# Fetching the sixteenth row of a second near tile by loaded addresses, with the work shared between the SP and ACT queues

A Trainium2 kernel in raw Bass, reviewed for correctness before it was run.

## The reference

~~~python
import numpy as np
import jax
import jax.numpy as jnp
def _softmax(x, axis=-1):
    return jax.nn.softmax(x, axis=axis)
def _gelu(x):
    return jax.nn.gelu(x, approximate=True)
def _silu(x):
    return jax.nn.silu(x)
def _sigmoid(x):
    return jax.nn.sigmoid(x)
def _layernorm(x, axis=-1, eps=1e-05):
    m = jnp.mean(x, axis=axis, keepdims=True)
    v = jnp.var(x, axis=axis, keepdims=True)
    return (x - m) / jnp.sqrt(v + eps)
def _scatter_add(tgt, idx, src, axis=0):
    return tgt.at[idx].add(src)
def _segment_sum(src, seg, n):
    return jax.ops.segment_sum(src, seg, n)
kernel_name = 'mk_adj_ffn_d1_adj_r2_6849b8'
def setup_inputs(seed: int=0):
    np.random.seed(seed)
    _w = jnp.asarray
    def _rec_inputs():
        import jax
        import jax.numpy as jnp
        _gk = jax.random.key(seed)
        x = -0.0002928 + 1 * jax.random.normal(jax.random.fold_in(_gk, 1), (8, 1024, 128), jnp.float32)
        _a = jax.random.bernoulli(jax.random.fold_in(_gk, 2), 0.0078125, (1024, 1024))
        _a = jnp.logical_or(_a, jnp.swapaxes(_a, -1, -2))
        _a = jnp.logical_or(_a, jnp.eye(1024, dtype=bool))
        adj = _a.astype(jnp.int32)
        return (x, adj)
    x, adj = _rec_inputs()
    def _L0_gnn_setup():
        import jax, jax.numpy as jnp
        import numpy as np
        ALPHA = 0.2
        key = jax.random.key(seed)
        k1, k2, k3, k4 = jax.random.split(key, 4)
        B, N, Din, Dout = (8, 1024, 128, 128)
        h = jax.random.normal(k1, (B, N, Din), dtype=jnp.float32)
        adj = jax.random.randint(k2, (N, N), 0, 2, dtype=jnp.int32)
        w_bound = float(np.sqrt(6.0 / (Din + Dout)))
        a_bound = float(np.sqrt(6.0 / (2 * Dout + 1)))
        W = jax.random.uniform(k3, (Din, Dout), dtype=jnp.float32, minval=-w_bound, maxval=w_bound)
        a = jax.random.uniform(k4, (2 * Dout, 1), dtype=jnp.float32, minval=-a_bound, maxval=a_bound)
        return {'h': h, 'adj': adj, 'W': W, 'a': a}
    _L0_gnn_all = _L0_gnn_setup()
    _L0_gnn_in = {k: v for k, v in _L0_gnn_all.items() if k in ('W', 'a')}
    del _L0_gnn_all
    def _L0_ffn_setup():
        import jax, jax.numpy as jnp
        import numpy as np
        DIM = 128
        HEADS = 8
        NUM_KEYS = 128
        NUM_KV = NUM_KEYS ** 2
        PK_TOPK = 16
        FINAL_TOPK = 16
        DIM_KEY = DIM // 2
        P = 2
        def _pk(x, Wq_pk, pk_keys):
            b, n, _ = x.shape
            q = (x @ Wq_pk).reshape(b, n, P, HEADS, DIM_KEY).transpose(2, 0, 1, 3, 4)
            sim = jnp.einsum('pbnhd,pkhd->pbnhk', q, pk_keys)
            scores, idx = jax.lax.top_k(sim, PK_TOPK)
            idx0 = idx[0]
            idx1 = idx[1] * NUM_KEYS
            index = (idx0[..., :, None] + idx1[..., None, :]).reshape(b, n, HEADS, PK_TOPK * PK_TOPK)
            score = (scores[0][..., :, None] + scores[1][..., None, :]).reshape(b, n, HEADS, PK_TOPK * PK_TOPK)
            final_scores, pk_idx = jax.lax.top_k(score, FINAL_TOPK)
            final_indices = jnp.take_along_axis(index, pk_idx, axis=-1)
            final_scores = jax.nn.softmax(final_scores, axis=-1)
            return (final_scores, final_indices)
        key = jax.random.key(seed)
        ks = jax.random.split(key, 7)
        b, n = (2, 512)
        std = 0.02
        x = jax.random.normal(ks[0], (b, n, DIM), dtype=jnp.float32)
        Wq_pk = jax.random.normal(ks[1], (DIM, P * HEADS * DIM_KEY), dtype=jnp.float32) * std
        pk_keys = jax.random.normal(ks[2], (P, NUM_KEYS, HEADS, DIM_KEY), dtype=jnp.float32) * std
        Wq = jax.random.normal(ks[3], (DIM, HEADS * DIM), dtype=jnp.float32) * std
        keys_table = jax.random.normal(ks[4], (NUM_KV * HEADS, DIM), dtype=jnp.float32) * std
        values_table = jax.random.normal(ks[5], (NUM_KV * HEADS, DIM), dtype=jnp.float32) * std
        Wo = jax.random.normal(ks[6], (DIM * HEADS, DIM), dtype=jnp.float32) * std
        return {'x': x, 'Wq_pk': Wq_pk, 'pk_keys': pk_keys, 'Wq': Wq, 'keys_table': keys_table, 'values_table': values_table, 'Wo': Wo}
    _L0_ffn_all = _L0_ffn_setup()
    _L0_ffn_in = {k: v for k, v in _L0_ffn_all.items() if k in ('Wq_pk', 'pk_keys', 'Wq', 'keys_table', 'values_table', 'Wo')}
    del _L0_ffn_all
    return {'x': x, 'adj': adj, 'L0_gnn_W': _L0_gnn_in['W'], 'L0_gnn_a': _L0_gnn_in['a'], 'L0_ffn_Wq_pk': _L0_ffn_in['Wq_pk'], 'L0_ffn_pk_keys': _L0_ffn_in['pk_keys'], 'L0_ffn_Wq': _L0_ffn_in['Wq'], 'L0_ffn_keys_table': _L0_ffn_in['keys_table'], 'L0_ffn_values_table': _L0_ffn_in['values_table'], 'L0_ffn_Wo': _L0_ffn_in['Wo']}
def reference(x, adj, L0_gnn_W, L0_gnn_a, L0_ffn_Wq_pk, L0_ffn_pk_keys, L0_ffn_Wq, L0_ffn_keys_table, L0_ffn_values_table, L0_ffn_Wo):
    import jax
    import jax.numpy as jnp
    def _L0_gnn_ref(h, adj, W, a):
        import jax, jax.numpy as jnp
        import numpy as np
        ALPHA = 0.2
        Wh = jnp.matmul(h, W)
        D = W.shape[1]
        e_src = jnp.matmul(Wh, a[:D])
        e_dst = jnp.matmul(Wh, a[D:])
        e = e_src + jnp.swapaxes(e_dst, 1, 2)
        e = jnp.where(e > 0, e, ALPHA * e)
        mask = (adj > 0)[None, :, :]
        e = jnp.where(mask, e, -jnp.inf)
        alpha_w = jax.nn.softmax(e, axis=-1)
        h_prime = jnp.matmul(alpha_w, Wh)
        return jax.nn.elu(h_prime)
    def _L0_ffn_ref(x, Wq_pk, pk_keys, Wq, keys_table, values_table, Wo):
        import jax, jax.numpy as jnp
        import numpy as np
        DIM = 128
        HEADS = 8
        NUM_KEYS = 128
        NUM_KV = NUM_KEYS ** 2
        PK_TOPK = 16
        FINAL_TOPK = 16
        DIM_KEY = DIM // 2
        P = 2
        def _pk(x, Wq_pk, pk_keys):
            b, n, _ = x.shape
            q = (x @ Wq_pk).reshape(b, n, P, HEADS, DIM_KEY).transpose(2, 0, 1, 3, 4)
            sim = jnp.einsum('pbnhd,pkhd->pbnhk', q, pk_keys)
            scores, idx = jax.lax.top_k(sim, PK_TOPK)
            idx0 = idx[0]
            idx1 = idx[1] * NUM_KEYS
            index = (idx0[..., :, None] + idx1[..., None, :]).reshape(b, n, HEADS, PK_TOPK * PK_TOPK)
            score = (scores[0][..., :, None] + scores[1][..., None, :]).reshape(b, n, HEADS, PK_TOPK * PK_TOPK)
            final_scores, pk_idx = jax.lax.top_k(score, FINAL_TOPK)
            final_indices = jnp.take_along_axis(index, pk_idx, axis=-1)
            final_scores = jax.nn.softmax(final_scores, axis=-1)
            return (final_scores, final_indices)
        b, n, d = x.shape
        q = (x @ Wq).reshape(b, n, HEADS, DIM) * DIM ** (-0.5)
        kv_scores, indices = _pk(x, Wq_pk, pk_keys)
        offsets = jnp.arange(HEADS, dtype=indices.dtype) * NUM_KV
        ind = indices + offsets[None, None, :, None]
        k = jnp.einsum('bnhk,bnhkd->bnhd', kv_scores, keys_table[ind])
        v = jnp.einsum('bnhk,bnhkd->bnhd', kv_scores, values_table[ind])
        sim = jnp.einsum('bihd,bjhd->bhij', q, k)
        neg = -jnp.finfo(sim.dtype).max
        causal = jnp.tril(jnp.ones((n, n), dtype=bool))
        sim = jnp.where(causal, sim, neg)
        attn = jax.nn.softmax(sim, axis=-1)
        out = jnp.einsum('bhij,bjhd->bhid', attn, v)
        out = out.transpose(0, 2, 1, 3).reshape(b, n, HEADS * DIM)
        return out @ Wo
    x = x + _L0_gnn_ref(_layernorm(x, axis=-1), adj, L0_gnn_W, L0_gnn_a)
    x = x + _L0_ffn_ref(_layernorm(x, axis=-1), L0_ffn_Wq_pk, L0_ffn_pk_keys, L0_ffn_Wq, L0_ffn_keys_table, L0_ffn_values_table, L0_ffn_Wo)
    return x
_drawn_inputs = setup_inputs
def setup_inputs(seed=0):
    import zlib
    import numpy as np
    out = dict(_drawn_inputs(seed))
    spreads = {}
    factors = {'L0_ffn_Wq_pk': 8.0,
     'L0_ffn_pk_keys': 8.0,
     'L0_ffn_Wq': 64.0,
     'L0_ffn_keys_table': 64.0,
     'L0_ffn_values_table': 8.0,
     'L0_ffn_Wo': 8.0}
    for name, (base, spread) in spreads.items():
        noise = np.random.default_rng([zlib.crc32(name.encode()), seed]).standard_normal(out[name].shape)
        drawn = base * np.exp(spread * noise) if base else spread * noise
        out[name] = jnp.asarray(drawn.astype(out[name].dtype))
    for name, factor in factors.items():
        out[name] = (out[name] * factor).astype(out[name].dtype)
    return out
~~~

## The kernel before

This version passed the check below.

Parts that the change does not touch are left out, as marked.

~~~python
from contextlib import ExitStack
import concourse.bass as bass
from concourse import mybir
ALU = mybir.AluOpType
ACT = mybir.ActivationFunctionType
F32 = mybir.dt.float32
BF16 = mybir.dt.bfloat16
I32 = mybir.dt.int32
U32 = mybir.dt.uint32
U8 = mybir.dt.uint8
AX_X = mybir.AxisListType.X
P = 128
BATCH = 8
N = 1024
TILES = N // P
HEADS = 8
DK = 64
TOPK = 16
NUM_KV = P * P
KV = 2 * P
KV_BYTES = 4 * KV
RING = 4
UNITS = TILES
PE_ROWS = 8
EPS = 1e-5
ALPHA = 0.2
EDGE = 256
LEAD = 2
SUMMED = UNITS - LEAD
FAR = (3, 7)
NEAR = 0
NEAR_ROWS = (0, 20, 20, 20, 20, 16, 16, 16)
SETS = FAR + (NEAR,)
FAR_ROW = TOPK - 1
LOADED = 32
BIG = 1e30
TAKEN = -3e38
STAIRS = [(0, 1, 16), (1, 1, 8), (2, 2, 5), (4, 4, 3), (8, 8, 1)]
CAND = sum(i * j for _, i, j in STAIRS)
def gat_and_product_key_attention(nc, x, adj, W, WT, a, WqpkT, keysT, Wq, table, Wo, out):
    with ExitStack() as ctx:
        def sb(name, shape, dt=F32):
            return ctx.enter_context(nc.sbuf_tensor(name, shape, dt))
        def bank(name, shape):
            return ctx.enter_context(nc.psum_tensor(name, shape, F32))
        def sem(name):
            return ctx.enter_context(nc.semaphore(name))
        ident = sb("ident", [P, P])
        causal = sb("causal", [P, P])
        rank_u = sb("rank_u", [P, CAND], U32)
        rank = sb("rank", [P, CAND])
        head_row = sb("head_row", [P, HEADS])
        mask = sb("mask", [P, TILES, N])
        w_ext = sb("w_ext", [P, P + 1])
        w_t = sb("w_t", [P, P])
        a_sb = sb("a_sb", [P, 2])
        a_ext = sb("a_ext", [P, P + 1])
        w_dst = sb("w_dst", [P, P])
        pk = sb("pk", [P, HEADS, 2, P])
        wq = sb("wq", [P, HEADS, P])
        wo = sb("wo", [P, HEADS, P])
        wq_cur = sb("wq_cur", [P, P])
        xin = sb("xin", [P, TILES, P])
        hn = sb("hn", [P, N])
        hnT = sb("hnT", [P, N])
        wh = sb("wh", [P, TILES, P + 1])
        dst = sb("dst", [P, N])
        edge = sb("edge", [P, N])
        row = sb("row", [P, 16])
        stat = sb("stat", [P, TILES, 6])
        mv = sb("mv", [P, TILES, 2])
        rstd = sb("rstd", [P, TILES])
# ... lines 73 to 96 left out
        ring = sb("ring", [P, RING, TOPK, KV])
        far = sb("far", [P, len(SETS), KV])
        far_at = sb("far_at", [P, len(SETS)], U32)
        far_row = sb("far_row", [1, len(SETS), P], U32)
        part = sb("part", [P, KV])
        kv = sb("kv", [P, TILES, KV])
        diag = sb("diag", [P, PE_ROWS, P])
# ... lines 104 to 130 left out
        dve_rows_dma = [sem(f"dve_rows_dma{t}") for t in range(UNITS)]
        far_row_dma = [sem(f"far_row_dma{t}") for t in SETS]
        far_dma = [sem(f"far_dma{t}") for t in SETS]
        consts = sem("consts")
        dve_step = sem("dve_step")
# ... lines 136 to 169 left out
        exp_top = sem("exp_top")
        idx_ready = sem("idx_ready")
        wgt_ready = sem("wgt_ready")
        rows_summed = sem("rows_summed")
        diag_ready = sem("diag_ready")
        pw_mm = sem("pw_mm")
# ... lines 176 to 189 left out
        dve_mark = sem("dve_mark")
        table_bytes = table.bitcast(U8).rearrange("r d -> (r d)")
        def gathered(n, t):
            return n * (TOPK - PE_ROWS - (t in SETS)) * 16 + (TOPK - PE_ROWS) * 16
        HALVES = [1 + (t >= 4) for t in range(TILES)]
        HALVES_ALL = sum(HALVES)
        def halves(n, t):
            return n * HALVES_ALL + sum(HALVES[:t])
        wpk_t = ring[0:DK, 0, :, :].rearrange("p a b -> p (a b)")[:, 0:2 * HEADS * P] \
            .rearrange("p (m n) -> p m n", n=P)
        keys_t = ring[0:DK, 1, :, :].rearrange("p a b -> p (a b)")[:, 0:2 * HEADS * P] \
            .rearrange("p (m n) -> p m n", n=P)
        block = ctx.enter_context(nc.Block())
        @block.sync
        def _(sp):
            sp.dma_start(xin[:], x[0].rearrange("(t p) d -> p t d", p=P)).then_inc(x_dma, 16)
            sp.dma_start(w_t[:], WT).then_inc(w_dma, 16)
            sp.dma_start(a_sb[:], a).then_inc(w_dma, 16)
            sp.dma_start(w_ext[:, 0:P], W).then_inc(w_dma, 16)
            sp.dma_start(mask[:].bitcast(I32), adj.rearrange("(t p) n -> p t n", p=P)).then_inc(adj_dma, 16)
            sp.dma_start(wpk_t, WqpkT).then_inc(in_dma, 16)
            sp.dma_start(keys_t, keysT).then_inc(in_dma, 16)
            sp.dma_start(wq[:], Wq.rearrange("p (h n) -> p h n", h=HEADS)).then_inc(in_dma, 16)
            sp.dma_start(wo[:], Wo.rearrange("(h p) n -> p h n", p=P)).then_inc(in_dma, 16)
            def stores(b):
                for t in range(TILES):
                    sp.wait_ge(y_added, b * HEADS * UNITS + (HEADS - 1) * UNITS + t + 1)
                    sp.sem_inc(sp_mark, 1)
                    src = acc[:, bass.ds(b % 2, 1), t * P:(t + 1) * P].rearrange("p o n -> p (o n)")
                    dst_ = out[bass.ds(b, 1), t * P:(t + 1) * P, :].rearrange("o p n -> (o p) n")
                    sp.dma_start(dst_, src).then_inc(out_dma, 16)
            def load(b):
                sp.wait_ge(g_xn, b * TILES)
                sp.sem_inc(sp_mark, 1)
                sp.dma_start(xin[:], x[bass.ds(b, 1)].rearrange("o (t p) d -> (o p) t d", p=P)) \
                    .then_inc(x_dma, 16)
            def far_begin(n, i):
                sp.wait_ge(idx_ready, n * UNITS + SETS[i] + 1)
                sp.sem_inc(sp_mark, 1)
                with nc.allow_non_contiguous_dma(reason="one table address of each token"):
                    sp.dma_start(far_row[0:1, i, :], far_at[:, i:i + 1]).then_inc(far_row_dma[i], 16)
            def far_fetch(n, i):
                sp.wait_ge(far_row_dma[i], n * 16)
                sp.sem_inc(sp_mark, 1)
                if not (isinstance(n, int) and n == 1):
                    sp.wait_ge(rows_summed, (n - 1) * UNITS + SETS[i] + 1)
                    sp.sem_inc(sp_mark, 1)
                for q in range(0, P, LOADED):
                    _, at = nc.values_load_multi_w_load_instructions(
                        far_row[0:1, i, q:q + LOADED], engines=[mybir.EngineType.SP],
                        min_val=0, max_val=(HEADS * NUM_KV - 1) * KV_BYTES,
                        skip_runtime_bounds_check_because="made of two positions below 128 and a head below 8")
                    for j in range(LOADED):
                        sp.dma_start(far[q + j:q + j + 1, i, :].bitcast(U8), table_bytes[bass.ds(at[j], KV_BYTES)]) \
                            .then_inc(far_dma[i], 16)
            last_set = len(FAR) - 1
            def far_sets(n, sets, final=False):
                for i in sets:
                    if i < last_set:
                        far_begin(n, i + 1)
                    elif not final:
                        far_begin(n + 1, 0)
                    far_fetch(n, i)
            def turn(b):
                far_sets((b + 1) * HEADS, range(0, last_set))
                stores(b)
                far_sets((b + 1) * HEADS, range(last_set, last_set + 1))
            load(1)
            far_begin(1, last_set + 1)
            far_begin(1, 0)
            far_fetch(1, last_set + 1)
            with sp.Fori(1, HEADS) as h:
                far_sets(h, range(len(FAR)))
            with sp.Fori(0, BATCH - 2) as b:
                load(b + 2)
                turn(b)
                with sp.Fori(1, HEADS) as h:
                    far_sets((b + 1) * HEADS + h, range(len(FAR)))
            turn(BATCH - 2)
            with sp.Fori(1, HEADS - 1) as h:
                far_sets((BATCH - 1) * HEADS + h, range(len(FAR)))
            far_sets(BATCH * HEADS - 1, range(len(FAR)), True)
            stores(BATCH - 1)
            sp.wait_ge(out_dma, BATCH * TILES * 16)
        @block.gpsimd
        def _(pool):
            nc.gpsimd.memset(ident[:], 0.0).then_inc(consts, 1)
            nc.gpsimd.memset(causal[:], 0.0).then_inc(consts, 1)
            nc.gpsimd.iota(rank_u[:], pattern=[[1, CAND]], base=0, channel_multiplier=0).then_inc(consts, 1)
            for h in range(HEADS):
                nc.gpsimd.memset(head_row[:, h:h + 1], float(h * NUM_KV)).then_inc(consts, 1)
            pool.wait_ge(consts, 3 + HEADS)
            nc.gpsimd.affine_select(out=ident[:], in_=ident[:], compare_op=ALU.not_equal, fill=1.0,
                                    base=0, pattern=[[-1, P]], channel_multiplier=1).then_inc(consts, 1)
            nc.gpsimd.affine_select(out=causal[:], in_=causal[:], compare_op=ALU.is_ge, fill=-BIG,
                                    base=0, pattern=[[-1, P]], channel_multiplier=1).then_inc(consts, 1)
            def gathers(t, first=False):
                for k in range(TOPK if first or t not in SETS else FAR_ROW):
                    pool.indirect_dma_start(
                        out=ring[:, t % RING, k, :], out_offset=None, in_=table,
                        in_offset=bass.IndirectOffsetOnAxis(ap=idx[:, t, k:k + 1], axis=0)) \
                        .then_inc(pe_rows_dma[t] if k < PE_ROWS else dve_rows_dma[t], 16)
            for t in range(UNITS):
                pool.wait_ge(idx_ready, t + 1)
                if t == 0:
                    pool.wait_ge(pk_mm, 4)
                if t >= RING:
                    pool.wait_ge(rows_summed, t - RING + 1)
                gathers(t, True)
            with pool.Fori(1, BATCH * HEADS) as n:
                for t in range(UNITS):
                    pool.wait_ge(idx_ready, n * UNITS + t + 1)
                    pool.wait_ge(rows_summed, n * UNITS + t - RING + 1)
                    pool.sem_inc(pool_mark, 1)
                    gathers(t)
        @block.scalar
        def _(act):
# ... lines 307 to 332 left out
            def graph_keep(bn, it, g):
                act.wait_ge(g_xnT, g + 1)
                act.sem_inc(act_mark, 1)
                nc.scalar.copy(xnT[:, bass.ds(bn % 2, 1), bass.ds(it * P, P)].rearrange("p o n -> p (o n)"),
                               ps_t[:, 1, :]).then_inc(g_xnT_copied, 1)
            def choose_begin(b, a_unit, t):
                if not isinstance(a_unit, int) or a_unit >= 2:
                    act.wait_ge(q_mm, a_unit - 1)
                act.wait_ge(g_xnT_copied, b * TILES + t + 1)
                act.sem_inc(act_mark, 1)
                nc.scalar.copy(xt[:, t % 2, :],
                               xnT[:, bass.ds(b % 2, 1), t * P:(t + 1) * P].rearrange("p o n -> p (o n)")) \
                    .then_inc(xt_copied, 1)
            def choose_query(a_unit, t):
                act.wait_ge(q_mm, a_unit + 1)
                nc.scalar.mul(qT[:, t * P:(t + 1) * P], ps_t[:, 2, :], float(P) ** -0.5).then_inc(q_copied, 1)
            def choose_softmax(a_unit):
                act.wait_ge(top_ready, a_unit + 1)
                nc.scalar.activation(ew[:], top[:], ACT.Exp, bias=ntop[:, 0:1],
                                     accum_out=ewsum[:, 0:1]).then_inc(exp_top, 1)
            def query_weights(h, heads_done):
                act.wait_ge(q_mm, heads_done * UNITS)
                act.sem_inc(act_mark, 1)
                nc.scalar.copy(wq_cur[:], wq[:, bass.ds(h, 1), :].rearrange("p o n -> p (o n)")) \
                    .then_inc(wq_copied, 1)
            def diagonals(n, t):
                act.wait_ge(pw_mm, n * UNITS + t)
                act.wait_ge(wgt_ready, n * UNITS + t + 1)
                for k in range(PE_ROWS):
                    nc.scalar.mul(diag[:, k, :], ident[:], wgt[:, t, k:k + 1]).then_inc(diag_ready, 1)
            def attend_begin(n, t):
                act.wait_ge(k_tp, n * UNITS + t + 1)
                nc.scalar.copy(kT[:, t * P:(t + 1) * P], ps_t[:, 0, :]).then_inc(k_copied, 1)
            def attend_exp(n, t):
                cols = (t + 1) * P
                act.wait_ge(max_ready, n * UNITS + t + 1)
                nc.scalar.activation(prob[:, 0:cols], ps_s[:, 0:cols], ACT.Exp, bias=nmax[:, 0:1],
                                     accum_out=psum_row[:, 0:1]).then_inc(p_exp, 1)
            def attend_turned(n, t):
                cols = (t + 1) * P
                for c in range(HALVES[t]):
                    m = min(512, cols - 512 * c)
                    act.wait_ge(p_tp, halves(n, t) + c + 1)
                    nc.scalar.copy(probT[:, c * 512:c * 512 + m], ps_p[:, c, 0:m]).then_inc(p_copied, 1)
            def attend_out(n, t):
                act.wait_ge(o_mm, n * UNITS + t + 1)
                nc.scalar.copy(oT[:], oT_ps).then_inc(o_copied, 1)
            near = len(FAR)
            def near_begin(n):
                act.wait_ge(idx_ready, n * UNITS + NEAR + 1)
                act.sem_inc(act_mark, 1)
                with nc.allow_non_contiguous_dma(reason="one table address of each token"):
                    act.dma_start(far_row[0:1, near, :], far_at[:, near:near + 1]).then_inc(far_row_dma[near], 16)
            def near_fetch(n, part):
                if NEAR_ROWS[part - 1] == 0:
                    act.wait_ge(far_row_dma[near], n * 16)
                    act.sem_inc(act_mark, 1)
                    act.wait_ge(rows_summed, (n - 1) * UNITS + NEAR + 1)
                    act.sem_inc(act_mark, 1)
                q = sum(NEAR_ROWS[:part])
                _, at = nc.values_load_multi_w_load_instructions(
                    far_row[0:1, near, q:q + NEAR_ROWS[part]], engines=[mybir.EngineType.Activation],
                    min_val=0, max_val=(HEADS * NUM_KV - 1) * KV_BYTES,
                    skip_runtime_bounds_check_because="made of two positions below 128 and a head below 8")
                for j in range(NEAR_ROWS[part]):
                    act.dma_start(far[q + j:q + j + 1, near, :].bitcast(U8), table_bytes[bass.ds(at[j], KV_BYTES)]) \
                        .then_inc(far_dma[near], 16)
            act.wait_ge(aux_mm, 1)
            nc.scalar.copy(w_ext[:, P:P + 1], wh_ps[:, 0:1]).then_inc(aux_copied, 1)
            nc.scalar.copy(w_dst[:], wh_ps[:, 1:P + 1]).then_inc(aux_copied, 1)
            projection(0)
            for g in range(4):
                act.wait_ge(pk_mm, g + 1)
                nc.scalar.copy(pk[:].rearrange("p h s n -> p (h s n)")[:, g * 512:(g + 1) * 512],
                               ps_s[:, g % 2 * 512:(g % 2 + 1) * 512]).then_inc(pk_copied, 1)
            act.wait_ge(in_dma, 4 * 16)
            nc.scalar.copy(wq_cur[:], wq[:, 0, :]).then_inc(wq_copied, 1)
            graph_exp(0)
            graph_copy(0)
            for it in range(TILES):
                if it >= LEAD:
                    diagonals(0, it - LEAD)
                graph_elu(it)
                graph_sqrt(it)
                graph_keep(0, it, it)
                choose_begin(0, it, it)
                choose_query(it, it)
                if it < TILES - 1:
                    graph_exp(it + 1)
                    graph_copy(it + 1)
                choose_softmax(it)
            choose_begin(0, UNITS, 0)
            diagonals(0, SUMMED)
            query_weights(1, 1)
            def head(b, h, n, graph, ahead, first=False):
                if ahead and not first:
                    query_weights((h + 1) % HEADS, n + 1)
                for t in range(UNITS):
                    g = n + TILES
                    behind = (n, t - 1) if t else (n - 1, UNITS - 1)
                    if graph and t == 4:
                        graph_elu(g)
                    if graph and t == 5:
                        graph_sqrt(g)
                    if t or not first:
                        attend_exp(*behind)
                    if graph and t == 6:
                        graph_keep(b + 1, h, g)
                    if ahead and t == 1 and not first:
                        near_begin(n + 1)
                    if ahead:
                        t1 = (t + 1) % UNITS
                        n1 = n + 1 + (t + 1) // UNITS
                        choose_begin(n1 // HEADS if graph else BATCH - 1, n1 * UNITS + t1, t1)
                    if t or not first:
                        attend_turned(*behind)
                    if ahead:
                        choose_softmax((n + 1) * UNITS + t)
                    attend_begin(n, t)
                    if t < UNITS - 1:
                        if not first or t + 1 > SUMMED:
                            diagonals(n, t + 1)
                    elif ahead:
                        diagonals(n + 1, 0)
                    if t or not first:
                        attend_out(*behind)
                    if ahead:
                        choose_query((n + 1) * UNITS + t, t)
                    if graph and t == 1:
                        graph_exp(g)
                    if graph and t == 2:
                        graph_copy(g)
                    if ahead and t >= 1 and not first:
                        near_fetch(n + 1, t)
                if not ahead:
                    attend_exp(n, UNITS - 1)
                    attend_turned(n, UNITS - 1)
                    attend_out(n, UNITS - 1)
            projection(1)
            head(0, 0, 0, True, True, True)
            with act.Fori(1, HEADS) as h:
                head(0, h, h, True, True)
            with act.Fori(1, BATCH - 1) as b:
                projection(b + 1)
                with act.Fori(0, HEADS) as h:
                    head(b, h, b * HEADS + h, True, True)
            last = BATCH - 1
            with act.Fori(0, HEADS - 1) as h:
                head(last, h, last * HEADS + h, False, True)
            head(last, HEADS - 1, BATCH * HEADS - 1, False, False)
        @block.tensor
        def _(pe):
            def projection(bn):
                if not isinstance(bn, int):
                    pe.wait_ge(p_copied, halves((bn - 1) * HEADS, 0) - HALVES[-1])
                elif bn:
                    pe.wait_ge(g_tp_copied, 2 * TILES)
                for c in range(2):
                    pe.wait_ge(hn_ready, TILES * bn + 4 * c + 4)
                    for j in range(4):
                        t = 4 * c + j
                        ins = nc.tensor.transpose(ps_p[:, c, j * P:(j + 1) * P], hn[:, t * P:(t + 1) * P], ident[:])
                    ins.then_inc(hn_tp, 1)
                pe.wait_ge(hnT_copied, 2 * bn + 2)
                if isinstance(bn, int) and bn == 0:
                    pe.wait_ge(aux_copied, 2)
                for t in range(TILES):
                    if t >= 2:
                        pe.wait_ge(wh_copied, TILES * bn + t - 1)
                    nc.tensor.matmul(ps_p[:, t % 2, 0:P + 1], hnT[:, t * P:(t + 1) * P], w_ext[:],
# ... lines 503 to 527 left out
            def similarities(h, a_unit, t):
                pe.wait_ge(xt_copied, a_unit + 1)
                pe.wait_ge(sim_read, a_unit)
                if isinstance(a_unit, int) and a_unit == 0:
                    pe.wait_ge(pk_copied, 4)
                nc.tensor.matmul(ps_sim, xt[:, t % 2, :],
                                 pk[:, bass.ds(h, 1), :, :].rearrange("p o s n -> p (o s n)"),
                                 start=True, stop=True).then_inc(sim_mm, 1)
            def query(a_unit, t):
# ... lines 537 to 541 left out
            def weigh(n, t, graph):
                u = n * UNITS + t
                pe.wait_ge(pe_rows_dma[t], (n + 1) * PE_ROWS * 16)
                pe.wait_ge(diag_ready, (u + 1) * PE_ROWS)
                pe.wait_ge(rows_summed, u)
                if t == 4 and graph:
                    pe.wait_ge(g_neg, n + TILES + 1)
                for k in range(PE_ROWS):
# ... lines 550 to 552 left out
            def turn_keys(n, t):
                u = n * UNITS + t
                pe.wait_ge(rows_summed, u + 1)
                pe.wait_ge(q_copied, min((n + 1) * UNITS + t, BATCH * HEADS * UNITS) if isinstance(n, int)
                           else (n + 1) * UNITS + t)
                if t == 6:
                    pe.wait_ge(g_xnT_copied, graph_rows[0])
                nc.tensor.transpose(ps_t[:, 0, :], kv[:, t, 0:P], ident[:]).then_inc(k_tp, 1)
            def scores(n, t):
                u = n * UNITS + t
                if isinstance(n, int) and u == 0:
                    pe.wait_ge(g_neg, TILES)
                pe.wait_ge(k_copied, u + 1)
# ... lines 566 to 575 left out
            def attend_turn(n, t, graph):
                u = n * UNITS + t
                first_unit = isinstance(u, int) and u == 0
                pe.wait_ge(p_exp, u + 1)
                pe.wait_ge(p_copied, halves(n, t))
                if t == 2 and graph:
                    pe.wait_ge(g_tp_copied, graph_rows[0] * 2)
                if t == UNITS - 1 or first_unit:
                    pe.wait_ge(dst_copied, batch_made[0] * 2)
                for c in range(HALVES[t]):
# ... lines 586 to 597 left out
            def attend_out(h, n, t):
                pe.wait_ge(o_copied, n * UNITS + t + 1)
                nc.tensor.matmul(y_ps, oT[:], wo[:, bass.ds(h, 1), :].rearrange("p o n -> p (o n)"),
                                 start=True, stop=True).then_inc(y_mm, 1)
            graph_rows = [None]
# ... lines 603 to 619 left out
            for it in range(TILES):
# ... lines 621 to 625 left out
                if it < TILES - 1:
                    graph_transposes(it + 1)
                    graph_sum(0, it + 1, ps_s)
            pe.wait_ge(rows_summed, SUMMED)
            similarities(1, UNITS, 0)
            def head(b, h, n, graph, ahead, first=False):
                heads_made[0] = n + 2
                batch_made[0] = b + 2 if graph else BATCH
                graph_rows[0] = n + TILES + 1 if graph else BATCH * TILES
                for t in range(UNITS):
                    behind = (n, t - 1) if t else (n - 1, UNITS - 1)
                    if not first or t >= SUMMED:
                        weigh(n, t, graph)
                    if graph and t == 6:
                        graph_turn(n + TILES, (n + 1) * UNITS + t)
                    if t or not first:
                        attend_turn(*behind, graph)
                    if t == 0 and not first:
                        attend_sum(*behind)
                    turn_keys(n, t)
                    if graph and t == 3:
                        graph_sum(b + 1, n + TILES, wh_ps)
                    if ahead:
                        t1 = (t + 1) % UNITS
                        n1 = n + 1 + (t + 1) // UNITS
# ... lines 651 to 653 left out
                    scores(n, t)
                    if ahead:
                        query((n + 1) * UNITS + t, t)
                    if graph and t == 2:
                        pe.wait_ge(p_copied, halves(n, 2))
                        graph_transposes(n + TILES)
                    if t:
                        attend_out(h, *behind)
                    elif not first:
                        attend_out((h + HEADS - 1) % HEADS, *behind)
                if not ahead:
                    attend_turn(n, UNITS - 1, graph)
                    attend_sum(n, UNITS - 1)
                    attend_out(h, n, UNITS - 1)
            projection(1)
            head(0, 0, 0, True, True, True)
            with pe.Fori(1, HEADS) as h:
                head(0, h, h, True, True)
            with pe.Fori(1, BATCH - 1) as b:
                projection(b + 1)
                with pe.Fori(0, HEADS) as h:
                    head(b, h, b * HEADS + h, True, True)
            last = BATCH - 1
            with pe.Fori(0, HEADS - 1) as h:
                head(last, h, last * HEADS + h, False, True)
            head(last, HEADS - 1, BATCH * HEADS - 1, False, False)
        @block.vector
        def _(dve):
            steps = [0]
            def step(ins):
                steps[0] += 1
                ins.then_inc(dve_step, 1)
                return steps[0]
            def after(count):
                dve.wait_ge(dve_step, count)
# ... lines 689 to 708 left out
            def graph_edges(bn, it, g):
                src = wh[:, bass.ds(it, 1), P:P + 1].rearrange("p o n -> p (o n)")
                m = mask[:, bass.ds(it, 1), :].rearrange("p o n -> p (o n)")
                dve.wait_ge(dst_copied, 2 * bn + 2)
                dve.wait_ge(g_exp, g)
# ... lines 714 to 730 left out
            def graph_elu(it, g, place):
# ... lines 732 to 737 left out
                nc.vector.tensor_scalar(hneg[:], hp[:], 0.0, None, ALU.min).then_inc(g_neg, 1)
                xrow = xin[:, bass.ds(it, 1), :].rearrange("p o n -> p (o n)")
                c = step(nc.vector.scalar_tensor_tensor(out=x1[:], in0=hp[:], scalar=0.0, in1=xrow,
                                                        op0=ALU.max, op1=ALU.add))
                after(c)
            def graph_out(bn, it, g, first):
                dve.wait_ge(g_elu, g + 1)
                c = step(nc.vector.scalar_tensor_tensor(out=x1[:], in0=hneg[:], scalar=-1.0, in1=x1[:],
                                                        op0=ALU.add, op1=ALU.add))
                after(c)
                c = step(nc.vector.bn_stats(gstat[:], x1[:]))
                if not first:
                    dve.wait_ge(out_dma, 16 * TILES * (bn - 1))
                c1 = step(nc.vector.tensor_scalar(
                    acc[:, bass.ds(bn % 2, 1), bass.ds(it * P, P)].rearrange("p o n -> p (o n)"),
                    x1[:], 0.0, None, ALU.add))
                after(c)
# ... lines 755 to 765 left out
            def add_row(n, t, k):
                w = wgt[:, t, k:k + 1]
                rows = ring[:, t % RING, k, :]
                if k == FAR_ROW and t in SETS and not (isinstance(n, int) and n == 0):
                    rows = far[:, SETS.index(t), :]
                    dve.wait_ge(far_dma[SETS.index(t)], P * 16)
                    dve.sem_clear(far_dma[SETS.index(t)])
                if k == PE_ROWS:
                    row_sum[0] = step(nc.vector.tensor_scalar(ps_part, rows, w, None, ALU.mult))
                    return
                after(row_sum[0])
                row_sum[0] = step(nc.vector.scalar_tensor_tensor(
                    out=part[:] if k == TOPK - 1 else ps_part, in0=rows, scalar=w, in1=ps_part,
                    op0=ALU.mult, op1=ALU.add))
            def sum_rows(n, t):
# ... lines 781 to 783 left out
                after(row_sum[0])
                nc.vector.tensor_tensor(kv[:, t, :], part[:], pw_ps, ALU.add).then_inc(rows_summed, 1)
            def no_row(n, t, k):
                pass
            def choose_sets(h, t, a_unit):
# ... lines 789 to 803 left out
                after(m[0])
                hrow = head_row[:, bass.ds(h, 1)]
                c = step(nc.vector.tensor_scalar(side[:, 0, 1, :], sidx[:, 0, :], hrow, None, ALU.add))
                after(m[1])
                nc.vector.tensor_scalar(side[:, 1, 1, :], sidx[:, 1, :], float(P), None, ALU.mult) \
                    .then_inc(sim_read, 1)
                return c
            def choose_sums(n, t, a_unit, c, add):
                add(n, t, PE_ROWS)
                add(n, t, PE_ROWS + 1)
                dve.wait_ge(sim_read, a_unit + 1)
                after(c)
                at = 0
                for i0, ni, nj in STAIRS:
                    o = cand[:, :, at:at + ni * nj].rearrange("p c (i j) -> p c i j", j=nj)
                    s0 = side[:, 0, :, i0:i0 + ni].unsqueeze(3).broadcast_to([P, 2, ni, nj])
                    s1 = side[:, 1, :, 0:nj].unsqueeze(2).broadcast_to([P, 2, ni, nj])
                    c = step(nc.vector.tensor_tensor(o, s0, s1, ALU.add))
                    at += ni * nj
                add(n, t, PE_ROWS + 2)
                after(c)
# ... lines 825 to 839 left out
                add(n, t, PE_ROWS + 7)
                return c
            def choose_rows(t, a_unit, c):
                after(c)
# ... lines 844 to 847 left out
                after(c)
                if t in SETS:
                    i = SETS.index(t)
                    step(nc.vector.tensor_scalar(far_at[:, i:i + 1], idxf[:, FAR_ROW:FAR_ROW + 1], float(KV_BYTES), None,
                                                 ALU.mult))
                nc.vector.tensor_copy(idx[:, t, :], idxf[:]).then_inc(idx_ready, 1)
            def weights(t, a_unit):
                dve.wait_ge(exp_top, a_unit + 1)
# ... lines 856 to 871 left out
            for it in range(TILES):
# ... lines 873 to 878 left out
                if it >= LEAD:
                    dve.wait_ge(dve_rows_dma[it - LEAD], (TOPK - PE_ROWS) * 16)
                    c = choose_sums(0, it - LEAD, it, c, add_row)
                    sum_rows(0, it - LEAD)
                else:
                    c = choose_sums(0, it, it, c, no_row)
                choose_rows(it, it, c)
# ... lines 886 to 891 left out
            def add_head(b, n, t):
# ... lines 893 to 896 left out
                dve.wait_ge(y_mm, u + 1)
                place = acc[:, bass.ds(b % 2, 1), t * P:(t + 1) * P].rearrange("p o n -> p (o n)")
                nc.vector.scalar_tensor_tensor(out=place, in0=y_ps, scalar=rz[:, 0:1], in1=place,
                                               op0=ALU.mult, op1=ALU.add).then_inc(y_added, 1)
            def head(b, h, n, graph, ahead, first=False):
                for t in range(UNITS):
                    a_unit = (n + 1) * UNITS + t
                    if ahead:
                        c = choose_sets((h + 1) % HEADS, t, a_unit)
                    if t == 0 and not first:
                        weights(UNITS - 1, a_unit - 1)
                    if t and ahead:
                        weights(t - 1, a_unit - 1)
                    if t >= 2:
                        add_head(b, n, t - 2)
                    elif not first:
                        add_head((n - 1) // HEADS, n - 1, UNITS - 2 + t)
                    if t:
                        row_max(n, t - 1)
                    elif not first:
                        row_max(n - 1, UNITS - 1)
                    dve.wait_ge(dve_rows_dma[t], gathered(n, t))
                    if first and t < SUMMED:
                        c = choose_sums(n, t, a_unit, c, no_row)
                        choose_rows(t, a_unit, c)
                    elif ahead:
                        c = choose_sums(n, t, a_unit, c, add_row)
                        sum_rows(n, t)
                        choose_rows(t, a_unit, c)
                    else:
                        dve.wait_ge(sim_mm, BATCH * HEADS * UNITS + 1)
                        for k in range(PE_ROWS, TOPK):
                            add_row(n, t, k)
                        sum_rows(n, t)
                    if graph:
# ... lines 932 to 936 left out
                        if t == 4:
                            graph_out(b + 1, h, g, first)
                        if t == 5:
                            graph_norm(g)
                if not ahead:
                    add_head(b, n, UNITS - 2)
                    row_max(n, UNITS - 1)
# ... lines 944 to 958 left out
def kernel(x, adj, L0_gnn_W, L0_gnn_a, L0_ffn_Wq_pk, L0_ffn_pk_keys, L0_ffn_Wq, L0_ffn_keys_table,
# ... lines 960 to 964 left out
    W = f(L0_gnn_W)
# ... lines 966 to 975 left out
    for name, v in ins.items():
        v = np.ascontiguousarray(v)
        arrays[f"in_{name}"] = v
        args.append(nc.dram_tensor(f"in_{name}", v.shape, mybir.dt.from_np(v.dtype), kind="ExternalInput").ap())
    args.append(nc.dram_tensor("out_x", (BATCH, N, P), F32, kind="ExternalOutput").ap())
# ... lines 981 to 983 left out
~~~

## The change

The Pool queue's indirect gathers are relieved of one more row per head. Tile 4 joins tiles 0, 3 and 7, whose sixteenth table row is fetched by plain DMAs with addresses loaded into registers. ACT now serves two near tiles in four parts of 32 rows each, one part per unit. Eight rows are issued before the attention output copy and the rest after the query copy. Head 1 is primed by SP, which fetches all of tile 0 and the first 96 rows of tile 4, and ACT fetches the last 32 rows at the start of head 1.

~~~diff
--- before.py
+++ after.py
@@ -27,13 +27,14 @@
 EDGE = 256
 LEAD = 2
 SUMMED = UNITS - LEAD
 FAR = (3, 7)
-NEAR = 0
-NEAR_ROWS = (0, 20, 20, 20, 20, 16, 16, 16)
-SETS = FAR + (NEAR,)
+NEAR = (0, 4)
+SETS = FAR + NEAR
+NEAR_UNITS = 4
 FAR_ROW = TOPK - 1
 LOADED = 32
+HIDDEN = 8
 BIG = 1e30
 TAKEN = -3e38
 STAIRS = [(0, 1, 16), (1, 1, 8), (2, 2, 5), (4, 4, 3), (8, 8, 1)]
 CAND = sum(i * j for _, i, j in STAIRS)
@@ -227,15 +228,15 @@
                 sp.wait_ge(idx_ready, n * UNITS + SETS[i] + 1)
                 sp.sem_inc(sp_mark, 1)
                 with nc.allow_non_contiguous_dma(reason="one table address of each token"):
                     sp.dma_start(far_row[0:1, i, :], far_at[:, i:i + 1]).then_inc(far_row_dma[i], 16)
-            def far_fetch(n, i):
+            def far_fetch(n, i, stop=P):
                 sp.wait_ge(far_row_dma[i], n * 16)
                 sp.sem_inc(sp_mark, 1)
                 if not (isinstance(n, int) and n == 1):
                     sp.wait_ge(rows_summed, (n - 1) * UNITS + SETS[i] + 1)
                     sp.sem_inc(sp_mark, 1)
-                for q in range(0, P, LOADED):
+                for q in range(0, stop, LOADED):
                     _, at = nc.values_load_multi_w_load_instructions(
                         far_row[0:1, i, q:q + LOADED], engines=[mybir.EngineType.SP],
                         min_val=0, max_val=(HEADS * NUM_KV - 1) * KV_BYTES,
                         skip_runtime_bounds_check_because="made of two positions below 128 and a head below 8")
@@ -255,11 +256,17 @@
                 stores(b)
                 far_sets((b + 1) * HEADS, range(last_set, last_set + 1))
             load(1)
             far_begin(1, last_set + 1)
+            far_fetch(1, last_set + 1)
             far_begin(1, 0)
-            far_fetch(1, last_set + 1)
-            with sp.Fori(1, HEADS) as h:
+            far_begin(1, last_set + 2)
+            far_fetch(1, 0)
+            far_begin(1, 1)
+            far_fetch(1, last_set + 2, P - LOADED)
+            far_begin(2, 0)
+            far_fetch(1, 1)
+            with sp.Fori(2, HEADS) as h:
                 far_sets(h, range(len(FAR)))
             with sp.Fori(0, BATCH - 2) as b:
                 load(b + 2)
                 turn(b)
@@ -376,28 +383,30 @@
                     nc.scalar.copy(probT[:, c * 512:c * 512 + m], ps_p[:, c, 0:m]).then_inc(p_copied, 1)
             def attend_out(n, t):
                 act.wait_ge(o_mm, n * UNITS + t + 1)
                 nc.scalar.copy(oT[:], oT_ps).then_inc(o_copied, 1)
-            near = len(FAR)
-            def near_begin(n):
-                act.wait_ge(idx_ready, n * UNITS + NEAR + 1)
+            def near_begin(n, i):
+                act.wait_ge(idx_ready, n * UNITS + SETS[i] + 1)
                 act.sem_inc(act_mark, 1)
                 with nc.allow_non_contiguous_dma(reason="one table address of each token"):
-                    act.dma_start(far_row[0:1, near, :], far_at[:, near:near + 1]).then_inc(far_row_dma[near], 16)
-            def near_fetch(n, part):
-                if NEAR_ROWS[part - 1] == 0:
-                    act.wait_ge(far_row_dma[near], n * 16)
+                    act.dma_start(far_row[0:1, i, :], far_at[:, i:i + 1]).then_inc(far_row_dma[i], 16)
+            def near_load(n, i, part):
+                if part == 0:
+                    act.wait_ge(far_row_dma[i], n * 16)
                     act.sem_inc(act_mark, 1)
-                    act.wait_ge(rows_summed, (n - 1) * UNITS + NEAR + 1)
+                    act.wait_ge(rows_summed, (n - 1) * UNITS + SETS[i] + 1)
                     act.sem_inc(act_mark, 1)
-                q = sum(NEAR_ROWS[:part])
+                q = part * LOADED
                 _, at = nc.values_load_multi_w_load_instructions(
-                    far_row[0:1, near, q:q + NEAR_ROWS[part]], engines=[mybir.EngineType.Activation],
+                    far_row[0:1, i, q:q + LOADED], engines=[mybir.EngineType.Activation],
                     min_val=0, max_val=(HEADS * NUM_KV - 1) * KV_BYTES,
                     skip_runtime_bounds_check_because="made of two positions below 128 and a head below 8")
-                for j in range(NEAR_ROWS[part]):
-                    act.dma_start(far[q + j:q + j + 1, near, :].bitcast(U8), table_bytes[bass.ds(at[j], KV_BYTES)]) \
-                        .then_inc(far_dma[near], 16)
+                return at
+            def near_rows(i, part, at, rows):
+                for j in rows:
+                    q = part * LOADED + j
+                    act.dma_start(far[q:q + 1, i, :].bitcast(U8), table_bytes[bass.ds(at[j], KV_BYTES)]) \
+                        .then_inc(far_dma[i], 16)
             act.wait_ge(aux_mm, 1)
             nc.scalar.copy(w_ext[:, P:P + 1], wh_ps[:, 0:1]).then_inc(aux_copied, 1)
             nc.scalar.copy(w_dst[:], wh_ps[:, 1:P + 1]).then_inc(aux_copied, 1)
             projection(0)
@@ -437,10 +446,10 @@
                     if t or not first:
                         attend_exp(*behind)
                     if graph and t == 6:
                         graph_keep(b + 1, h, g)
-                    if ahead and t == 1 and not first:
-                        near_begin(n + 1)
+                    if ahead and t in (1, 1 + NEAR_UNITS) and not first:
+                        near_begin(n + 1, len(FAR) + t // NEAR_UNITS)
                     if ahead:
                         t1 = (t + 1) % UNITS
                         n1 = n + 1 + (t + 1) // UNITS
                         choose_begin(n1 // HEADS if graph else BATCH - 1, n1 * UNITS + t1, t1)
@@ -453,18 +462,24 @@
                         if not first or t + 1 > SUMMED:
                             diagonals(n, t + 1)
                     elif ahead:
                         diagonals(n + 1, 0)
+                    fetch = not first and (ahead or t == 0)
+                    if fetch:
+                        near = len(FAR) + (t - 1) % UNITS // NEAR_UNITS
+                        part = (t - 1) % NEAR_UNITS
+                        at = near_load(n + 1 if t else n, near, part)
+                        near_rows(near, part, at, range(0, HIDDEN))
                     if t or not first:
                         attend_out(*behind)
                     if ahead:
                         choose_query((n + 1) * UNITS + t, t)
                     if graph and t == 1:
                         graph_exp(g)
                     if graph and t == 2:
                         graph_copy(g)
-                    if ahead and t >= 1 and not first:
-                        near_fetch(n + 1, t)
+                    if fetch:
+                        near_rows(near, part, at, range(HIDDEN, LOADED))
                 if not ahead:
                     attend_exp(n, UNITS - 1)
                     attend_turned(n, UNITS - 1)
                     attend_out(n, UNITS - 1)
~~~

## The check

The check is the build for the chip, then a run in the instruction-level simulator with its race detector on. The run must end, and the outputs must be finite and agree with the reference within bounds. The ways it can end:

A. it passes
B. a data race: two accesses to the same memory (SBUF, PSUM or DRAM) that nothing orders, a PSUM bank conflict among them
C. a semaphore race: a wait that different increments can meet, or an increment or clear that is not ordered with a wait and can change what the wait sees
D. deadlock or hang: instructions wait on each other for ever, whether the build finds the cycle, the simulator stops, or the run times out
E. NaN or inf turns up in an output or on the way
F. wrong values: finite, but they differ from the reference by more than the check allows
G. a read of memory that was never written or still holds another tile's data, or an access out of bounds
H. the build refuses the kernel: no space, an operand or instruction that the hardware rules do not allow, or a check of the builder such as low-precision accumulation
I. the chip stops the program with an error

## The review, before the run

`SETS` is now (3, 7, 0, 4). Set 3 is tile 4.

**Row counts.** In ACT, unit t fetches set `len(FAR) + (t - 1) % UNITS // NEAR_UNITS`, part `(t - 1) % NEAR_UNITS`.
- Units 1–4 of head n fetch set 2 for n+1.
- Units 5–7 fetch parts 0–2 of set 3 for n+1.
- Unit 0 of the next head fetches part 3.

Head 1 gets 128 rows of set 2 from SP. Its set 3 gets 96 rows from SP and 32 from ACT. The last head runs the fetch only at t = 0, which completes set 3 for n = 63. Each DVE wait of `P * 16` therefore receives exactly 2048.

**Pool and `gathered`.** Both test `t in SETS`, so tile 4 drops to seven DVE rows for n ≥ 1 on both sides. Safe.

**`far_dma` clear.** New increments follow `rows_summed >= (n - 1) * UNITS + SETS[i] + 1`, which comes after the clear. Head 1 has no earlier clear. Safe with two issuing queues, because the wait needs the full total.

**`far_at` and `far_row` reuse.** DVE rewrites `far_at[:, 3]` in `choose_rows` after the same trip's `far_dma[3]` wait. That wait implies the old address DMA was consumed. ACT's `near_begin(2, 3)` waits `idx_ready` 21, which follows DVE's unit (1,4) and hence SP's register loads. Safe.

**Deadlock.**
- SP's waits on `idx_ready` are 9, 12, 13, 16, 20. The wait for 20 needs DVE through (1,3), hence set 2 and set 0 of head 1, both fetched earlier.
- DVE at (1,4) needs SP's 96 rows, issued before `far_begin(2, 0)`, and ACT's 32 at (1,0). ACT at (1,0) needs nothing from DVE (1,4).
- `near_begin` at t = 5 follows `attend_exp(n, 4)`, so its `idx_ready` is already met.

No cycle found.

**Space and registers.** `far`, `far_row` and `far_at` grow by about 1.5 KB per partition, and two semaphores are added. ACT now holds 24 of its 32 loaded registers across `attend_out`, `choose_query` and the graph steps. SP already holds 32 at a time, but for a shorter stretch. A small build risk.

**Read of `far_row[0:1, 3, 96:128]` at head 1, t = 0.** This place deserves the least trust.
- The writer is the DMA of SP's `far_begin(1, last_set + 2)`, which signals `far_row_dma[3]`.
- The reader is ACT's `near_load(n, near, part)` with n = 1, near = 3, part = 3. Its only wait on the address row sits under `if part == 0:`.
- For later heads the wait was done in part 0, at t = 5 of the previous head. For head 1, SP did part 0, and head 0 on ACT skips all near work because `fetch` requires `not first`. ACT has therefore never waited on `far_row_dma[3]`.

An indirect order is missing too. By then ACT has waited `k_tp` for (1,0), so `rows_summed` 9, so DVE's wait on `far_dma[2]`. Those DMAs come from `far_fetch(1, last_set + 1)`, which stands before `far_begin(1, last_set + 2)` in SP's program. DVE's `idx_ready` 13 only permits that DMA to be issued; it does not show that it landed.

SP's own wait on `far_row_dma[3]` first becomes visible elsewhere through `far_dma[3]`, `far_dma[1]` or the next set-0 address DMA. None of these can have reached ACT at (1,0). Queue order would not help either: the Trainium skill's DMA page says only the full completion semaphore shows that data has landed.

By time the row probably arrives several units earlier, since `idx_ready` 13 is made in head 0 trip 4. The values would then come out right and no NaN would appear. A detector working from semaphores should still report the DMA write against ACT's register load. A pass would need it to ignore register loads.

**Numerics.** The same row, weight and summation order are used for tile 4. Safe.

Chances: A 17%, B 68%, C 3%, D 2%, E 0.5%, F 1%, G 2%, H 6%, I 0.5%.

Forecast: B.

## The result

The version failed with a data race.

~~~text
RaceCondition: Single-core race (core 0)
READ(far_row) without proper synchronization with prior op WRITE(far_row) that updates far_row_dma4 to 16, but this READ only waited on far_row_dma4 >= 0. The prior op is SDMA packets on HWDGE queue of SP (qSPDynamicHW) engines 0,1,2,3,4,5,6,7,8,9,10,11,12,13,14,15 (#140 on engine 0).
Prior Instruction I-462 :  SP DMACopy out=[dt.uint32@far_row_set+384:[[512, 1], [1, 128], [1, 1]]] in=[dt.uint32@far_at_set+3:[[4, 128], [1, 1], [1, 1]]] queue=qSPDynamicHW mode=Copy oob_is_err=True cce_op=AluOpType.bypass single_packet=False ant_dge_precooked=False  update:S[far_row_dma4]+=16
Current Instruction I-8006 : ACT TensorLoad out=[R[Activation_tmp_load_far_row_7974], R[Activation_tmp_load_far_row_7975], R[Activation_tmp_load_far_row_7976], R[Activation_tmp_load_far_row_7977], R[Activation_tmp_load_far_row_7978], R[Activation_tmp_load_far_row_7979], R[Activation_tmp_load_far_row_7980], R[Activation_tmp_load_far_row_7981], R[Activation_tmp_load_far_row_7982], R[Activation_tmp_load_far_row_7983], R[Activation_tmp_load_far_row_7984], R[Activation_tmp_load_far_row_7985], R[Activation_tmp_load_far_row_7986], R[Activation_tmp_load_far_row_7987], R[Activation_tmp_load_far_row_798 [cut]
~~~

## The repair

A later version passed the same check. Against the failing version:

~~~diff
--- before.py
+++ after.py
@@ -384,19 +384,19 @@
             def attend_out(n, t):
                 act.wait_ge(o_mm, n * UNITS + t + 1)
                 nc.scalar.copy(oT[:], oT_ps).then_inc(o_copied, 1)
             def near_begin(n, i):
                 act.wait_ge(idx_ready, n * UNITS + SETS[i] + 1)
                 act.sem_inc(act_mark, 1)
                 with nc.allow_non_contiguous_dma(reason="one table address of each token"):
                     act.dma_start(far_row[0:1, i, :], far_at[:, i:i + 1]).then_inc(far_row_dma[i], 16)
             def near_load(n, i, part):
-                if part == 0:
+                if part in (0, NEAR_UNITS - 1):
                     act.wait_ge(far_row_dma[i], n * 16)
                     act.sem_inc(act_mark, 1)
                     act.wait_ge(rows_summed, (n - 1) * UNITS + SETS[i] + 1)
                     act.sem_inc(act_mark, 1)
                 q = part * LOADED
                 _, at = nc.values_load_multi_w_load_instructions(
                     far_row[0:1, i, q:q + LOADED], engines=[mybir.EngineType.Activation],
                     min_val=0, max_val=(HEADS * NUM_KV - 1) * KV_BYTES,
                     skip_runtime_bounds_check_because="made of two positions below 128 and a head below 8")
~~~

## Why

**The fault.** The change splits the first fetch of set 3 (tile 4) between two queues, and leaves the wait for its address row on only one of them.

SP writes the row with `far_begin(1, last_set + 2)`. With `last_set` = 1 this is i = 3, and `SETS[3]` is 4. The tool's prior instruction agrees: an SP copy to `far_row_set+384`, which is 3 × 128, from `far_at_set+3`, with `update:S[far_row_dma4]+=16`.

SP then fetches rows 0 to 95 with `far_fetch(1, last_set + 2, P - LOADED)`. That function begins with its own wait on `far_row_dma[i]`, so SP is ordered. Rows 96 to 127 are left to ACT.

ACT skips all near work in head 0, because `fetch = not first and (ahead or t == 0)` and the `near_begin` condition both exclude the first head. The first trip of `act.Fori(1, HEADS)` is head 1. At t = 0, `near` is 2 + 7 // 4 = 3 and `part` is (0 - 1) % 4 = 3. The call is `near_load(1, 3, 3)`. Its wait stands under `if part == 0:` and is skipped, and the register load reads `far_row[0:1, 3, 96:128]`.

Part 0 of set 3 on ACT first runs at t = 5 of that same trip. At t = 0, ACT has therefore waited for nothing on this semaphore, which is the message's `far_row_dma4 >= 0` against an update to 16. From head 2 on, the wait for a set-3 row has already been made in part 0 at t = 5 of the head before, and part 3 inherits it by program order.

No other chain supplies the order. Before the load, ACT has waited in `attend_begin` for `k_tp`, which rests on the summed rows of unit (1, 0) and so on `far_dma[2]`. SP issues those copies before the address copy. DVE's `idx_ready` of 13 permits the copy to be issued and does not show that it finished. SP's first wait on `far_row_dma[3]` comes after its fetch of tile 3, and DVE consumes that fetch only at unit (1, 3).

**The repair.** The one changed line is `if part in (0, NEAR_UNITS - 1):`. At head 1, t = 0, ACT now waits `far_row_dma[3]` ≥ 1 × 16 before the load. That is the full increment of the copy in question, taken by the engine that reads. This cures the missing order and does not merely quiet the check.

In later heads the wait asks for n × 16, which part 0 has already seen. For part 3 of set 2, at t = 4, it is likewise repeated and harmless. The wait cannot close a cycle: SP's copy needs `idx_ready` 13, from head 0, and tile 0's fetch before it.

The `rows_summed` wait under the same condition asks for 5 at head 1. ACT already stands behind `rows_summed` 9 there, so this wait contributes nothing to the cure. The `HIDDEN` split and Pool's shorter gathers have nothing to do with the fault.

**Not settled.** The tool's line for the current instruction is cut before its source operand, so part 3 follows from the value 0 and the code. The runs also do not show whether the address row had in fact landed at the time of the load.

## On a chip

It could do harm: the Trainium skill's page on DMA bandwidth and descriptors says that only the full completion semaphore shows that a DMA's data has landed, and ACT waits for none here. A late row would put old bytes into the address registers, with the runtime bounds check skipped in the code, so up to 32 tokens of tile 4 in head 1 could get wrong table rows or an invalid address. The copy's wait on `idx_ready` is met in unit 4 of head 0, so it may well land in time on every run, and nothing shown measures that.

## The review in hindsight

The review forecast B and named the exact pair: the write of `far_begin(1, last_set + 2)` and the load in `near_load(n, near, part)` with n = 1, near = 3, part = 3.

The deciding step was to ask who ran part 0 for head 1. It found "For head 1, SP did part 0, and head 0 on ACT skips all near work", so the `if part == 0:` wait had never run on ACT when part 3 was loaded. It then tried the indirect order through `k_tp` and `far_dma[2]`, and rejected it because those copies stand before the address copy in SP's program. It also ruled out that SP's own wait on `far_row_dma[3]` had reached ACT by then. That left no chain it could name to excuse the load.

It left 17% for a pass in case the detector ignored register loads. The report names an `ACT TensorLoad`, so register loads are tracked.

## What to carry to other kernels

When a job in parts carries its wait in the first part only, and a change lets another engine do the first part on the priming trip, check each remaining part on its own engine for that trip. A wait made by one engine does not by itself order another. Trace the first trip separately from the steady loop: here only the first trip lacked the wait, which later trips inherit from the trip before. For a DMA that another engine will read, a wait for its full completion count on the reading engine gives the order, and so does a chain that starts from that completion; a chain that starts from its permission to be issued does not.
